# A change to a kernel

A Trainium2 kernel in raw Bass. Each change is traced through the code before it is run; then its result is given, and at the end why.

## The inputs

From the reference program:

~~~python
kernel_name = 'mk_conv_seq_d4_conv_nhwc512_r4_7338f1'
~~~

The reference program's inputs, by name, type and shape:

~~~text
x: float32 [8, 32, 32, 128]
L0_conv_gn_scale: float32 [128]
L0_conv_gn_bias: float32 [128]
L0_conv_w_qkv: float32 [128, 384]
L0_conv_w_out: float32 [128, 128]
L0_conv_b_out: float32 [128]
L1_conv_t: float32 [8]
L1_conv_gn_scale: float32 [128]
L1_conv_gn_bias: float32 [128]
L1_conv_w_qkv: float32 [128, 384]
L1_conv_b_qkv: float32 [384]
L1_conv_w_out: float32 [128, 128]
L1_conv_b_out: float32 [128]
L2_conv_ln_g: float32 [128]
L2_conv_ln_b: float32 [128]
L2_conv_Wq: float32 [128, 128]
L2_conv_bq: float32 [128]
L2_conv_Wk: float32 [128, 128]
L2_conv_bk: float32 [128]
L2_conv_Wv: float32 [128, 128]
L2_conv_bv: float32 [128]
L2_conv_Wp: float32 [128, 128]
L2_conv_bp: float32 [128]
L3_conv_gamma: float32 [128]
L3_conv_beta: float32 [128]
L3_conv_wq: float32 [128, 128]
L3_conv_bq: float32 [128]
L3_conv_wk: float32 [128, 128]
L3_conv_bk: float32 [128]
L3_conv_wv: float32 [128, 128]
L3_conv_bv: float32 [128]
L3_conv_wp: float32 [128, 128]
L3_conv_bp: float32 [128]
~~~

## The kernel

This version passes the check below. Parts that the changes do not touch are left out, as marked.

~~~python
from contextlib import ExitStack
import numpy as np
import concourse.bass as bass
from concourse import mybir
P = 128
IMAGES, TOKENS, CHANNELS = 8, 1024, 128
PAIR = 2
STAGES = 8
NEXT = STAGES
HEAD_STAGES = 4
HEADS, HD = 8, 16
GROUP = 4
KT = TOKENS // P
HALF = TOKENS // 2
# ... lines 15 to 22 stand in the diff
FULL_SCALE = float(CHANNELS) ** -0.5
GN_EPS, LN_EPS = 1e-5, 1e-3
# ... lines 25 to 34 left out
LN_STAGES = [4, 5]
NO_BANK = ("stats", "apply", "ln")
def layer_of(s):
    return s % STAGES // 2
def projections(s):
    return [(n, s) for n in ("k0", "k1", "q0", "q1", "v0", "v1")]
def head_chunks():
    at = {}
    def put(slot, *names):
        at.setdefault(slot, []).extend(names)
    put(2, ("in0", 1))
    put(3, ("in1", 1))
    for s in range(HEAD_STAGES):
# ... lines 48 to 54 left out
        else:
            for i, n in zip((5, 6, 7, 8, 9), ("turn0", "turn1", "ln", "back0", "back1")):
                put(a + i, (n, s + 1))
# ... lines 58 to 100 stand in the diff
    FIRST = [("in0", NEXT), ("in1", NEXT), ("stats", NEXT), ("gn1", NEXT), ("gn2", NEXT),
             ("apply", NEXT), *projections(NEXT)]
    def __init__(self, main, then):
        self.main, self.then = main, then
        self.heads, self.fulls, self.tiles = head_chunks(), full_chunks(then), tile_slots()
        self.order = []
# ... lines 107 to 171 stand in the diff
def attention_blocks(nc, x, weights, vectors, v_bias, averages, out):
    with ExitStack() as ctx:
# ... lines 174 to 184 left out
        qbias = sb("qbias", [P, 4])
# ... lines 186 to 191 left out
        hT = sb("hT", [P, PAIR, TOKENS])
        xtok = sb("xtok", [P, KT, CHANNELS])
        q32 = sb("q32", [P, PAIR, TOKENS])
        k32 = sb("k32", [P, PAIR, TOKENS])
        q_parts = sb("q_parts", [P, 3, 2, HALF], BF16)
        k_parts = sb("k_parts", [P, 3, 2, HALF], BF16)
        rest = sb("rest", [P, HALF])
# ... lines 199 to 203 left out
        o_turn = sb("o_turn", [P, 2, HALF // 32, 32])
        o_scale = sb("o_scale", [P, 2, HALF // 32, 32])
# ... lines 206 to 210 left out
        stats = sb("stats", [P, KT, nc.vector.BN_STATS_DIM])
# ... lines 212 to 217 left out
        gscale = sb("gscale", [P, 1])
        gshift = sb("gshift", [P, 2])
        neg_max1 = sb("neg_max1", [P, 4])
        sum1 = sb("sum1", [P, 4])
        inv1 = sb("inv1", [P, 4])
        qs = q_stack[:, :].rearrange("p (i a h t) -> p i a h t", i=PAIR, a=2, h=HEADS)
        ks = k_stack[:, :].rearrange("p (i a h t) -> p i a h t", i=PAIR, a=2, h=HEADS)
        p_full = probs[:, 0, :, :].rearrange("p (n a) k -> p n (a k)", n=2)
        pT_full = [q_stack[:, HEADS * TOKENS:].bitcast(F32).rearrange("p (k q) -> p k q", k=QT),
                   probs[:, 1:3, :, :].rearrange("p n (m a) k -> p (n m) (a k)", m=2)]
        ident = avg[:, 2 * P:3 * P]
        group_avg = {0: avg[:, 0:P], 1: avg[:, P:2 * P], 3: avg[:, P:2 * P]}
        def w_of(layer, n):
            return w[:, (3 * layer + n) * P:(3 * layer + n + 1) * P]
        def w_out(layer, g=0):
            n = 12 + (2 * layer + g if layer < 2 else 2 + layer)
            return w[:, n * P:(n + 1) * P]
        def vec_of(layer, n):
            return vec[:, 5 * layer + n:5 * layer + n + 1]
        pairs = psum("pairs", [P, 2, 2, HALF])
        outs = psum("outs", [P, HALF])
        work = psum("work", [P, WORK_BANKS, HALF])
        scratch = {n: nc.dram_tensor(f"{n}_scratch", [3, 2 * HEADS, HD, HALF], BF16, kind="Internal").ap()
# ... lines 241 to 245 left out
        bank_read = sem("bank_read")
# ... lines 247 to 257 left out
        shift_in = sem("shift_in")
        pair_full = sem("pair_full")
        exp_done = sem("exp_done")
        pv_done = sem("pv_done")
        o_turned = sem("o_turned")
# ... lines 263 to 267 left out
        f_exp = sem("f_exp")
        f_inv = sem("f_inv")
        f_norm = sem("f_norm")
        f_turned = sem("f_turned")
        f_copied = [sem("f_copied_lo"), sem("f_copied_hi")]
        f_pv = sem("f_pv")
        f_out = sem("f_out")
        y_stored = sem("y_stored")
        def run(plan, loads, stores):
            use = plan.use
            main, then = plan.main, plan.then
# ... lines 279 to 282 left out
            def x_of(s):
                return x_next[:, :] if s == NEXT else xT[:, s % 2, :]
            def tiles_of(half):
# ... lines 286 to 293 stand in the diff
                    def load_images():
                        for i, image in enumerate(loads):
                            sp.dma_start(xin[:, i, :, :], image).then_inc(image_loaded, 16)
                    def stack(s):
                        n_th = plan.head_stages.index(s)
                        for i, (n, parts) in enumerate((("k", k_parts), ("q", q_parts))):
                            sp.wait_ge(split, 12 * n_th + 6 * (i + 1))
                            for j in range(3):
                                to = scratch[n][j].rearrange("(a h) r t -> (h r) a t", a=2)
# ... lines 303 to 310 left out
                    def shift(r):
                        first = GROUP * (r // 2 % 2)
                        sp.wait_ge(bank_read, use["shift", r] + 1)
                        for j in range(SHIFT):
                            row = qs[STACK + j:STACK + j + 1, r // 4 % 2, r % 2, first:first + GROUP, :]
                            sp.dma_start(row.rearrange("o h (n q) -> o (h n) q", n=QT),
                                         shift_parts[:, j, :]).then_inc(shift_in, 16)
                    def store(i, image):
                        sp.wait_ge(bank_read, use["turned1", STAGES - PAIR + i] + 1)
                        sp.dma_start(image, result_of(i)).then_inc(y_stored, 16)
                    if not main:
                        load_images()
                        sp.dma_start(avg[:, :], averages).then_inc(setup_loads, 16)
                        sp.dma_start(vec[:, :], vectors).then_inc(setup_loads, 16)
# ... lines 325 to 346 stand in the diff
                def _(pool):
                    def inverse_root(s):
                        n = KT if s in LN_STAGES else 1
                        if s in LN_STAGES:
                            pool.wait_ge(ln_step, LN_STEPS * LN_STAGES.index(s) + 3)
                        else:
                            pool.wait_ge(bank_read, use["gn2", s] + 1)
# ... lines 354 to 366 stand in the diff
                        pool.wait_ge(split, done + 2)
                        nc.gpsimd.tensor_tensor(parts[:, 2, t, :], rest[:, :], parts[:, 1, t, :],
# ... lines 369 to 381 left out
                    for s in range(HEAD_STAGES):
# ... lines 383 to 389 left out
                        if s + 1 == HEAD_STAGES:
                            scale_outputs(4 * s)
# ... lines 392 to 402 stand in the diff
                    def chunk(name, s):
                        kind, half, layer = kind_of(name), half_of(name), layer_of(s)
                        if kind not in ("in", "turn", "back", "q", "k", "shift", "turned"):
                            return
                        cols = slice(HALF * half, HALF * (half + 1))
                        bank = bank_of(name, s)
                        by_token = bank.rearrange("p (j c) -> p j c", c=CHANNELS)
                        if kind == "shift" and s > plan.rounds[0]:
                            act.wait_ge(shift_in, 32 * plan.rounds.index(s))
                        act.wait_ge(bank_full, use[name, s] + 1)
                        if kind == "in":
                            nc.scalar.copy(x_of(s)[:, cols], bank).then_inc(bank_read, 1)
                        elif kind == "turn":
                            nc.scalar.copy(xtok[:, tiles_of(half), :], by_token).then_inc(bank_read, 1)
                        elif kind == "back":
                            nc.scalar.activation(hT[:, s % 2, cols], bank, ACT.Identity,
# ... lines 419 to 429 stand in the diff
                                                            bias=bias, scale=scale)
                            last.then_inc(bank_read, 1)
                        elif kind == "shift":
                            nc.scalar.copy(shift_parts[:, 0, :], bank[0:TILES // 2, 0:P]
                                           ).then_inc(shift_hi, 1)
                        elif kind == "turned":
                            nc.scalar.copy(result_of(s)[:, tiles_of(half), :], by_token
                                           ).then_inc(bank_read, 1)
                    def exp(u, n):
# ... lines 439 to 442 left out
                        nc.scalar.activation(probs[:, u % PROB_RING, 2 * n:2 * n + 2, :],
                                             pairs[:, t % 2, :, :], ACT.Exp, scale=HEAD_SCALE
                                             ).then_inc(exp_done, 1)
# ... lines 446 to 458 stand in the diff
                        act.wait_ge(qbias_ready, 4)
                        for kind, key in plan.order:
                            if kind == "chunk":
                                chunk(*key)
                        return
                    for slot in range(SLOTS):
                        exp(slot, 0)
# ... lines 466 to 497 stand in the diff
                        kind, half, layer = kind_of(name), half_of(name), layer_of(s)
                        cols = slice(HALF * half, HALF * (half + 1))
                        if s in plan.gn_stages:
                            step0 = GN_STEPS * plan.gn_stages.index(s)
                        if kind == "stats":
                            source = ("in1", s) if s in (1, NEXT) else ("out1", s - 2)
                            dve.wait_ge(bank_read, use[source] + 1)
# ... lines 505 to 524 left out
                        elif kind == "apply":
                            dve.wait_ge(rstd_ready, plan.stages.index(s) + 1)
                            nc.vector.tensor_tensor(gscale[:, :], rstd[:, 0:1], vec_of(layer, 0),
                                                    ALU.mult).then_inc(gn_step, 1)
                            dve.wait_ge(gn_step, step0 + 6)
                            nc.vector.tensor_tensor(gshift[:, 0:1], gmean[:, :], gscale[:, :], ALU.mult
                                                    ).then_inc(gn_step, 1)
                            dve.wait_ge(gn_step, step0 + 7)
# ... lines 533 to 539 stand in the diff
                            step0 = LN_STEPS * LN_STAGES.index(s)
                            dve.wait_ge(bank_read, use["turn1", s] + 1)
                            for j in range(KT):
                                last = nc.vector.bn_stats(stats[:, j, :], xtok[:, j, :])
                            last.then_inc(ln_step, 1)
                            dve.wait_ge(ln_step, step0 + 1)
                            for j in range(KT):
                                last = nc.vector.bn_aggr(mv[:, j, :], stats[:, j, :])
# ... lines 548 to 599 left out
                    def turn_outputs(r):
                        dve.wait_ge(pv_done, KT * (r + 1))
                        if r >= 2:
                            dve.wait_ge(o_scaled, r - 1)
                        nc.vector.transpose(o_turn[:, r % 2, :, :].rearrange("p b c -> p (b c)"),
                                            outs[:, :]).then_inc(o_turned, 1)
                        dve.wait_ge(o_turned, r + 1)
                        nc.vector.reciprocal(o_inv[:, r % 2, :], o_turn[:, r % 2, :, HD]
                                             ).then_inc(o_inverse, 1)
                    def turn_back(r):
                        half = slice(HALF * (r % 2), HALF * (r % 2 + 1))
                        dve.wait_ge(o_scaled, r + 1)
                        nc.vector.transpose(oT[:, r // 2 % 2, half],
                                            o_scale[:, r % 2, :, :].rearrange("p b c -> p (b c)")
                                            ).then_inc(o_ready, 1)
                    def full_max(n):
                        dve.wait_ge(f_scores, n + 1)
# ... lines 617 to 622 stand in the diff
                        nc.vector.memset(k_stack[STACK:STACK + SHIFT, :].bitcast(F32), TWO_ONES)
                        dve.wait_ge(setup_loads, 64)
                        for layer in range(4):
                            scale = 1.0 if layer < 2 else FULL_SCALE
                            nc.vector.tensor_scalar(qbias[:, layer:layer + 1], vec_of(layer, 2), scale,
                                                    None, ALU.mult).then_inc(qbias_ready, 1)
# ... lines 629 to 634 left out
                    for slot in range(SLOTS):
# ... lines 636 to 638 left out
                        if r >= 0 and slot % KT == (7 if r % 4 < 2 else 3):
                            turn_back(r)
                        for t in plan.tiles.get(slot, []):
# ... lines 642 to 688 stand in the diff
                        kind, half, layer = kind_of(name), half_of(name), layer_of(s)
                        if kind in NO_BANK:
                            return
                        cols = slice(HALF * half, HALF * (half + 1))
                        bank = bank_of(name, s)
                        wait_for_bank(("chunk", (name, s)))
                        if use[name, s] >= 1:
                            pe.wait_ge(bank_read, use[name, s])
# ... lines 697 to 702 left out
                        elif kind == "gn1":
                            pe.wait_ge(gn_step, GN_STEPS * plan.gn_stages.index(s) + 3)
                            last = nc.tensor.matmul(bank[:, 0:1], group_avg[layer], mv[:, 0, 0:1],
                                                    start=True, stop=True)
                        elif kind == "gn2":
                            pe.wait_ge(gn_step, GN_STEPS * plan.gn_stages.index(s) + 5)
                            last = nc.tensor.matmul(bank[:, 0:1], group_avg[layer], var_in[:, :],
                                                    start=True, stop=True)
                        elif kind in ("q", "k"):
# ... lines 712 to 723 stand in the diff
                            last = nc.tensor.transpose(bank[0:TILES // 2, 0:P], neg_max[:, s % 2, :],
                                                       ident)
                        elif kind == "out":
                            if s < HEAD_STAGES:
                                pe.wait_ge(o_ready, 4 * s + 2 + half + 1)
                                for g in range(2):
                                    last = nc.tensor.matmul(bank, w_out(layer, g), oT[:, g, cols],
                                                            start=g == 0, stop=g == 1)
                            else:
                                pe.wait_ge(f_out, 2 * (s - HEAD_STAGES) + half + 1)
# ... lines 734 to 740 stand in the diff
                                                           xT[:, s % 2, P * t:P * (t + 1)], ident)
                        elif kind == "back":
                            pe.wait_ge(ln_step, LN_STEPS * (LN_STAGES.index(s) + 1))
                            for j in range(QT):
                                last = nc.tensor.transpose(bank[:, P * j:P * (j + 1)],
                                                           xtok[:, QT * half + j, :], ident)
                        last.then_inc(bank_full, 1)
                    def score_tile(r, n):
                        i, head = r // 4 % 2, GROUP * (r // 2 % 2) + n // KT
                        t, keys = n // 2 % QT, n % 2
                        if n == 0 and r % 4 == 0:
                            stage = r // 4 if r < ROUNDS else NEXT
                            for name in "kq":
                                pe.wait_ge(stacked[name], 96 * (plan.head_stages.index(stage) + 1))
                        wait_for_bank(("tile", (r, n)))
                        nc.tensor.matmul(work[:, plan.bank["tile", (r, n)], :],
                                         qs[0:STACK, i, r % 2, head, P * t:P * (t + 1)],
                                         ks[0:STACK, i, keys, head, :],
# ... lines 759 to 766 stand in the diff
                            head = GROUP * (r // 2 % 2) + 2 * n + h
                            last = nc.tensor.matmul(
# ... lines 769 to 772 left out
                        last.then_inc(pair_full, 1)
                    def values(u):
                        r, key = u // KT, u % KT
                        pe.wait_ge(exp_done, 2 * (u + 1))
                        if key == 0 and r > 0:
                            pe.wait_ge(o_turned, r)
                        for h in range(GROUP):
                            last = nc.tensor.matmul(outs[2 * HD * h:2 * HD * (h + 1), :],
                                                    v_heads[:, r // 4 % 2, key,
                                                            GROUP * (r // 2 % 2) + h, :],
# ... lines 783 to 793 stand in the diff
                                                    q32[:, s % 2, P * t:P * (t + 1)],
# ... lines 795 to 805 stand in the diff
                        m = s - HEAD_STAGES
                        if k == 0:
                            copied = KT * m + (half + 1) * QT
# ... lines 809 to 815 stand in the diff
                                                start=k == 0, stop=k == KT - 1)
                        if k == KT - 1:
                            last.then_inc(f_pv, 1)
                    def do(kind, key):
                        if kind == "chunk":
                            chunk(*key)
                        elif kind == "tile":
                            score_tile(*key)
                        elif kind == "pair":
# ... lines 825 to 864 stand in the diff
        def images(tensor, first):
            return [image_at(tensor, first + i) for i in range(PAIR)]
        run(Plan(main=False, then=True), images(x, 0), [])
        with nc.Fori(0, IMAGES // PAIR - 1) as step:
            run(Plan(main=True, then=True), images(x, step * PAIR + PAIR), images(out, step * PAIR))
        run(Plan(main=True, then=False), [], images(out, IMAGES - PAIR))
# ... lines 871 to 912 left out
~~~

## The check

Each version is built for the chip and then run in the instruction-level simulator with its race detector on. The run must end, and the outputs must be finite and agree with the reference within bounds. A version can fail by a data race, a semaphore race, a deadlock, NaN or inf, wrong values, a read of memory that it has not written, or a refusal by the build. The simulator fills memory that was never written with NaN and refuses most reads of bytes that still belong to an earlier tile.

## Change 1, to the kernel above

~~~diff
--- before.py
+++ after.py
@@ -15,8 +15,10 @@
 QT = KT // 2
 ROUNDS = 4 * HEAD_STAGES
 SLOTS = KT * ROUNDS
+FULL_TILES = KT * (STAGES - HEAD_STAGES)
 TILES = GROUP * KT
 AHEAD = 3
+FIRST_ROUNDS = 2
 PROB_RING = 3
 WORK_BANKS = 3
 HEAD_SCALE = float(HD) ** -0.5
@@ -58,43 +60,51 @@
         for i, n in enumerate(projections(s + 1)):
             put(a + 9 + i, n)
     put(SLOTS - 4, ("out0", HEAD_STAGES - 1))
-    for r in range(1, ROUNDS):
-        put(KT * (r - 1) + (5 if r > 1 else 6), ("shift", r))
+    for r in range(FIRST_ROUNDS, ROUNDS):
+        put(KT * (r - 1) + 5, ("shift", r))
     return at
 def full_chunks(then):
     at = {}
     def put(s, t, *names):
         at.setdefault((s, t), []).extend(names)
     for s in range(HEAD_STAGES, STAGES):
-        if s > HEAD_STAGES:
-            put(s, 0, ("out0", s - 1))
-        put(s, 1 if s > HEAD_STAGES else 0, ("out1", s - 1))
         n = s + 1
-        if n in LN_STAGES:
+        if s == HEAD_STAGES:
+            put(s, 0.5, ("out1", s - 1))
             put(s, 1, ("turn0", n), ("turn1", n))
             put(s, 2, ("ln", n))
-            put(s, 3, ("back0", n), ("back1", n))
-        elif n < STAGES:
-            put(s, 2, ("stats", n), ("gn1", n))
-            put(s, 3, ("gn2", n), ("apply", n))
+            put(s, 3, ("back0", n))
+            put(s, 3.5, ("back1", n))
+        else:
+            put(s, 0, ("out0", s - 1))
+            put(s, 3, ("out1", s - 1))
+            if n < STAGES:
+                put(s, 3.5, ("stats", n))
+                put(s, 4, ("gn1", n))
+                put(s, 4.5, ("gn2", n))
+                put(s, 4.5, ("apply", n))
         if n < STAGES:
-            for i, c in enumerate(projections(n)):
-                put(s, 4 + i // 2, c)
+            for c, t in zip(projections(n), (5, 5, 5.5, 5.5, 6.5, 7.5)):
+                put(s, t, c)
     if then:
-        put(STAGES - 2, 6, ("in0", NEXT))
-        put(STAGES - 2, 7, ("in1", NEXT))
-        put(STAGES - 1, 0, ("stats", NEXT), ("gn1", NEXT))
-        put(STAGES - 1, 1, ("gn2", NEXT), ("apply", NEXT))
-        for i, c in enumerate(projections(NEXT)):
-            put(STAGES - 1, 2 + i // 2, c)
-    put(STAGES - 1, 5, ("turned0", STAGES - 2))
-    put(STAGES - 1, 6, ("turned1", STAGES - 2))
+        put(HEAD_STAGES, 6, ("in0", NEXT))
+        put(HEAD_STAGES, 7, ("in1", NEXT))
+        s = HEAD_STAGES + 1
+        put(s, 0, ("stats", NEXT))
+        put(s, 0.5, ("gn1", NEXT))
+        put(s, 1, ("gn2", NEXT), ("apply", NEXT))
+        for c, t in zip(projections(NEXT), (1.5, 2, 2, 2.5, 6, 7)):
+            put(s, t, c)
+        put(STAGES - 1, 5.5, ("shift", ROUNDS))
+    put(STAGES - 1, 4.5, ("turned0", STAGES - 2))
+    put(STAGES - 1, 5, ("turned1", STAGES - 2))
     return at
 def tile_slots():
     at = {}
-    for r in range(1, ROUNDS):
+    for r in range(FIRST_ROUNDS, ROUNDS):
         for n in range(TILES):
-            slot = KT * (r - 1) - AHEAD + n // GROUP if r > 1 else 6 * n // TILES
+            slot = KT * (r - 1) - AHEAD
+            slot = slot + n // GROUP if r > FIRST_ROUNDS else (slot + KT) * n // TILES
             at.setdefault(slot, []).append((r, n))
     return at
 class Plan:
@@ -107,65 +117,78 @@
         if main:
             for slot in range(SLOTS):
                 self.order += self.slot(slot)
-            for s in range(HEAD_STAGES, STAGES):
-                for t in range(KT):
-                    self.order.append(("turn", KT * (s - HEAD_STAGES) + t))
-                    self.order += [("chunk", c) for c in self.fulls.get((s, t), [])]
-            self.order += self.tail()
+            self.full_order = self.one_head()
+            self.order += self.full_order
         else:
             self.order += [("chunk", c) for c in self.FIRST]
-            self.order += [("tile", (ROUNDS, n)) for n in range(TILES)]
-            self.order.append(("chunk", ("shift", ROUNDS)))
-        self.stages = (list(range(1, STAGES)) if main else []) + [NEXT] * then
+            for r in self.next_rounds():
+                self.order += [("tile", (r, n)) for n in range(TILES)]
+                self.order.append(("chunk", ("shift", r)))
+        self.stages = (list(range(1, STAGES)) if main else [])
+        if then:
+            self.stages.insert(LN_STAGES[-1], NEXT)
         self.gn_stages = [s for s in self.stages if s not in LN_STAGES]
         self.head_stages = [s for s in self.stages if s < HEAD_STAGES or s == NEXT]
-        self.rounds = (list(range(1, ROUNDS)) if main else []) + [ROUNDS] * then
-        self.bank, self.before, self.use, held, turn = {}, {}, {}, {}, 0
+        self.rounds = (list(range(FIRST_ROUNDS, ROUNDS)) if main else []) + self.next_rounds()
+        self.bank, self.before, self.use, held, n = {}, {}, {}, {}, 0
         for item in self.order:
             kind, key = item
-            if kind == "chunk" and key[0] in NO_BANK or kind in ("pair", "values"):
+            if kind == "chunk" and key[0] in NO_BANK or kind not in ("chunk", "tile", "turn"):
                 continue
-            if kind == "turn":
-                banks = [0, 1]
-            elif not main or self.in_rounds(item):
-                banks = [turn % WORK_BANKS]
-                turn += 1
-            elif kind == "tile":
-                banks = [key[1] % 2]
-            else:
-                banks = [2]
-            self.bank[item] = banks[0]
-            self.before[item] = [held[b] for b in banks if b in held]
-            for b in banks:
-                held[b] = item
+            bank = n % WORK_BANKS
+            n += 1
+            self.bank[item], self.before[item] = bank, held.get(bank)
+            held[bank] = item
             if kind == "chunk":
                 self.use[key] = len(self.use)
-    def in_rounds(self, item):
-        kind, key = item
-        if kind == "tile":
-            return key[0] < ROUNDS
-        return any(key in c for c in self.heads.values())
+    def next_rounds(self):
+        return [ROUNDS + r for r in range(FIRST_ROUNDS)] if self.then else []
     def slot(self, slot):
         tiles = [("tile", t) for t in self.tiles.get(slot, [])]
         chunks = [("chunk", c) for c in self.heads.get(slot, [])]
         return [("pair", 2 * slot), *tiles[0:2], ("pair", 2 * slot + 1), *tiles[2:3],
                 ("values", slot - 1), *tiles[3:], *chunks]
-    def tail(self):
-        chunks = [("chunk", (n, STAGES - 1)) for n in ("out0", "out1", "turned0", "turned1")]
-        tiles = [("tile", (ROUNDS, n)) for n in range(TILES)] if self.then else []
-        order = []
-        for half in range(2):
-            for k in range(KT):
-                order += [("values", ("last", half, k)), *tiles[:1]]
-                tiles = tiles[1:]
-            if half == 1:
-                order.append(chunks[0])
-        for c in chunks[1:]:
-            order += [*tiles[:5], c]
-            tiles = tiles[5:]
-        order += tiles
-        if self.then:
-            order.append(("chunk", ("shift", ROUNDS)))
+    def one_head(self):
+        order = [("values", SLOTS - 1), ("outputs", ROUNDS - 1), ("scores", 0), ("back", ROUNDS - 1), ("scores", 1),
+                 ("norm", 0)]
+        tiles = [("tile", (r, n)) for r in self.next_rounds() for n in range(TILES)]
+        tiles_from = KT * 2 + 2
+        def take(n):
+            taken = tiles[:n]
+            del tiles[:n]
+            return taken
+        for n in range(FULL_TILES):
+            s, t = HEAD_STAGES + n // KT, n % KT
+            share = -(-len(tiles) // (FULL_TILES + 2 - n)) if n >= tiles_from else 0
+            order += [("turn", (n, 0)), ("turn", (n, 1))]
+            if n + 1 < FULL_TILES:
+                order.append(("norm", n + 1))
+            order += take(share // 4)
+            if n + 2 < FULL_TILES:
+                order.append(("scores", n + 2))
+            order += [("chunk", c) for c in self.fulls.get((s, t), [])]
+            if t >= QT:
+                steps = [(s, 0, 2 * (t - QT) + k) for k in range(2)]
+            elif s > HEAD_STAGES:
+                steps = [(s - 1, 1, k) for k in range(3 * t, min(3 * t + 3, KT))]
+            else:
+                steps = []
+            left = share - share // 4
+            for i, step in enumerate(steps):
+                order += [("value", step), *take(left // 3)]
+            order += [("chunk", c) for c in self.fulls.get((s, t + 0.5), [])]
+            if steps:
+                order += take(left - len(steps) * (left // 3))
+        s = STAGES - 1
+        order.append(("chunk", ("out0", s)))
+        for k in range(KT):
+            order += [("value", (s, 1, k)), *take(1)]
+            if k == 2:
+                order.append(("chunk", ("turned0", s)))
+        order += take(len(tiles))
+        order += [("chunk", ("out1", s))]
+        order += [("chunk", ("shift", r)) for r in self.next_rounds()[1:]]
+        order += [("chunk", ("turned1", s))]
         return order
     def tile_ordinal(self, r, n):
         return TILES * self.rounds.index(r) + n
@@ -286,8 +309,14 @@
                 return slice(QT * half, QT * (half + 1))
             def result_of(s):
                 return xtok[:, :, :] if s % 2 == 0 else hT[:, 1, :].rearrange("p (j c) -> p j c", j=KT)
-            def bank_of(name, s):
-                return work[:, plan.bank["chunk", (name, s)], :]
+            def h_of(s):
+                return xtok[:, :, :].rearrange("p j c -> p (j c)") if s == NEXT else hT[:, s % 2, :]
+            def whole_of(n, s):
+                if s == NEXT:
+                    return {"q": o_turn, "k": o_scale}[n][:, :, :, :].rearrange("p a b c -> p (a b c)")
+                return {"q": q32, "k": k32}[n][:, s % 2, :]
+            def bank_of(*chunk):
+                return work[:, plan.bank["chunk", chunk], :]
             with nc.Block() as block:
                 @block.sync
                 def _(sp):
@@ -325,22 +354,24 @@
                         sp.dma_start(w[:, :], weights).then_inc(setup_loads, 16)
                         sp.dma_start(vb[:, :, :], v_bias.partition_broadcast(P)).then_inc(setup_loads, 16)
                         stack(NEXT)
-                        shift(ROUNDS)
+                        for r in plan.rounds:
+                            shift(r)
                         sp.wait_ge(shift_in, 32 * len(plan.rounds))
                         return
                     if then:
                         sp.wait_ge(bank_read, use["in1", 1] + 1)
                         load_images()
-                    for r in range(1, ROUNDS):
+                    for r in range(FIRST_ROUNDS, ROUNDS):
                         if r % 4 == 3 and r // 4 + 1 < HEAD_STAGES:
                             stack(r // 4 + 1)
                         shift(r)
                     if then:
                         stack(NEXT)
-                    for i, image in enumerate(stores):
-                        store(i, image)
+                    store(0, stores[0])
+                    for r in plan.next_rounds():
+                        shift(r)
+                    store(1, stores[1])
                     if then:
-                        shift(ROUNDS)
                         sp.wait_ge(shift_in, 32 * len(plan.rounds))
                     sp.wait_ge(y_stored, 16 * PAIR)
                 @block.gpsimd
@@ -354,13 +385,13 @@
                         nc.gpsimd.tensor_tensor(rstd[:, 0:n], var_eps[:, 0:n], minus_half[:, 0:n],
                                                 ALU.pow).then_inc(rstd_ready, 1)
                     def split_half(s, name):
-                        whole, parts = (k32, k_parts) if name[0] == "k" else (q32, q_parts)
+                        whole, parts = whole_of(name[0], s), k_parts if name[0] == "k" else q_parts
                         t = half_of(name)
                         done = 12 * plan.head_stages.index(s) + 3 * ["k0", "k1", "q0", "q1"].index(name)
                         pool.wait_ge(bank_read, use[name, s] + 1)
                         if done:
                             pool.wait_ge(split, done)
-                        nc.gpsimd.tensor_tensor(rest[:, :], whole[:, s % 2, HALF * t:HALF * (t + 1)],
+                        nc.gpsimd.tensor_tensor(rest[:, :], whole[:, HALF * t:HALF * (t + 1)],
                                                 parts[:, 0, t, :], ALU.subtract).then_inc(split, 1)
                         pool.wait_ge(split, done + 1)
                         nc.gpsimd.tensor_copy(parts[:, 1, t, :], rest[:, :]).then_inc(split, 1)
@@ -392,11 +423,9 @@
                         scale_outputs(4 * s + 1)
                         scale_outputs(4 * s + 2)
                     scale_outputs(ROUNDS - 1)
-                    for s in range(HEAD_STAGES + 1, STAGES):
+                    for s in plan.stages[HEAD_STAGES:]:
                         inverse_root(s)
-                    if then:
-                        inverse_root(NEXT)
-                        for n, _ in projections(NEXT)[:4]:
+                        for n, _ in projections(NEXT)[:4] if s == NEXT else ():
                             split_half(NEXT, n)
                 @block.scalar
                 def _(act):
@@ -419,11 +448,11 @@
                                                  bias=vec_of(layer, 1), scale=vec_of(layer, 0)
                                                  ).then_inc(bank_read, 1)
                         elif kind in ("q", "k"):
-                            to, parts, bias, scale = (k32, k_parts, vec_of(layer, 3), 1.0)
+                            parts, bias, scale = k_parts, vec_of(layer, 3), 1.0
                             if kind == "q":
-                                to, parts, bias = q32, q_parts, qbias[:, layer:layer + 1]
+                                parts, bias = q_parts, qbias[:, layer:layer + 1]
                                 scale = 1.0 if layer < 2 else FULL_SCALE
-                            last = nc.scalar.activation(to[:, s % 2, cols], bank, ACT.Identity,
+                            last = nc.scalar.activation(whole_of(kind, s)[:, cols], bank, ACT.Identity,
                                                         bias=bias, scale=scale)
                             if s in plan.head_stages:
                                 last = nc.scalar.activation(parts[:, 0, half, :], bank, ACT.Identity,
@@ -446,13 +475,21 @@
                     def full_exp(n):
                         act.wait_ge(f_max, n + 1)
                         if n >= 2:
-                            act.wait_ge(f_turned, n - 1)
+                            act.wait_ge(f_turned, 2 * (n - 1))
                         nc.scalar.activation(p_full[:, n % 2, :],
                                              pairs[:, n % 2, :, :].rearrange("p a k -> p (a k)"), ACT.Exp,
                                              bias=neg_max1[:, n % 4:n % 4 + 1],
                                              accum_out=sum1[:, n % 4:n % 4 + 1]).then_inc(f_exp, 1)
-                    def full_out(m, half):
-                        act.wait_ge(f_pv, 2 * m + half + 1)
+                    def full_copy(n):
+                        act.wait_ge(f_turned, 2 * n + 1)
+                        m, t = n // KT, n % KT
+                        if m >= 1 and t % QT == 0:
+                            act.wait_ge(f_pv, 2 * m - 1 + t // QT)
+                        nc.scalar.copy(pT_full[0][:, :, P * t:P * (t + 1)],
+                                       work[:, plan.bank["turn", (n, 0)], :].rearrange(
+                                           "p (k q) -> p k q", q=P)).then_inc(f_copied[0], 1)
+                    def full_out(s, half):
+                        act.wait_ge(f_pv, 2 * (s - HEAD_STAGES) + half + 1)
                         nc.scalar.copy(oT[:, 0, HALF * half:HALF * (half + 1)], outs[:, :]
                                        ).then_inc(f_out, 1)
                     if not main:
@@ -466,32 +503,15 @@
                         exp(slot, 1)
                         for c in plan.heads.get(slot, []):
                             chunk(*c)
-                    full_exp(0)
-                    full_exp(1)
-                    for m, s in enumerate(range(HEAD_STAGES, STAGES)):
-                        for t in range(KT):
-                            n = KT * m + t
-                            if t == 6 and s + 1 < STAGES:
-                                full_out(m, 0)
-                            act.wait_ge(f_turned, n + 1)
-                            if t == 0 and m >= 1:
-                                act.wait_ge(f_pv, 2 * m)
-                            nc.scalar.copy(pT_full[0][:, :, P * t:P * (t + 1)],
-                                           work[:, 0, :].rearrange("p (k q) -> p k q", q=P)
-                                           ).then_inc(f_copied[0], 1)
-                            if t + 2 < KT:
-                                full_exp(n + 2)
-                            for c in plan.fulls.get((s, t), []):
-                                chunk(*c)
-                        if s + 1 < STAGES:
-                            full_exp(KT * (m + 1))
-                            full_out(m, 1)
-                            full_exp(KT * (m + 1) + 1)
-                    for kind, key in plan.tail():
+                    for kind, key in plan.full_order:
                         if kind == "chunk":
                             chunk(*key)
-                        elif kind == "values" and key[2] == KT - 1:
-                            full_out(STAGES - 1 - HEAD_STAGES, key[1])
+                        elif kind == "scores":
+                            full_exp(key)
+                        elif kind == "turn" and key[1] == 0:
+                            full_copy(key[0])
+                        elif kind == "value" and key[2] == KT - 1:
+                            full_out(key[0], key[1])
                 @block.vector
                 def _(dve):
                     def chunk(name, s):
@@ -533,7 +553,7 @@
                             nc.vector.tensor_tensor(gshift[:, 1:2], vec_of(layer, 1), gshift[:, 0:1],
                                                     ALU.subtract).then_inc(gn_step, 1)
                             dve.wait_ge(gn_step, step0 + 8)
-                            nc.vector.tensor_scalar(hT[:, s % 2, :], x_of(s), gscale[:, :],
+                            nc.vector.tensor_scalar(h_of(s), x_of(s), gscale[:, :],
                                                     gshift[:, 1:2], ALU.mult, ALU.add
                                                     ).then_inc(h_ready, 1)
                         elif kind == "ln":
@@ -617,6 +637,22 @@
                         nc.vector.tensor_reduce(neg_max1[:, n % 4:n % 4 + 1],
                                                 pairs[:, n % 2, :, :].rearrange("p a k -> p (a k)"),
                                                 AX_X, ALU.max, negate=True).then_inc(f_max, 1)
+                    def full_normalise(n):
+                        dve.wait_ge(f_exp, n + 1)
+                        nc.vector.reciprocal(inv1[:, n % 4:n % 4 + 1], sum1[:, n % 4:n % 4 + 1]
+                                             ).then_inc(f_inv, 1)
+                        dve.wait_ge(f_inv, n + 1)
+                        nc.vector.tensor_scalar(p_full[:, n % 2, :], p_full[:, n % 2, :],
+                                                inv1[:, n % 4:n % 4 + 1], None, ALU.mult
+                                                ).then_inc(f_norm, 1)
+                    def full_copy(n):
+                        dve.wait_ge(f_turned, 2 * n + 2)
+                        m, t = n // KT, n % KT
+                        if m >= 1 and t % QT == 0:
+                            dve.wait_ge(f_pv, 2 * m - 1 + t // QT)
+                        nc.vector.tensor_copy(pT_full[1][:, :, P * t:P * (t + 1)],
+                                              work[:, plan.bank["turn", (n, 1)], :].rearrange(
+                                                  "p (k q) -> p k q", q=P)).then_inc(f_copied[1], 1)
                     if not main:
                         nc.vector.memset(minus_half[:, :], -0.5)
                         nc.vector.memset(v_heads[:, :, :, :, HD:2 * HD], 1.0)
@@ -642,47 +678,30 @@
                             tile_maximum(*t)
                         for c in plan.heads.get(slot, []):
                             chunk(*c)
-                    turn_outputs(ROUNDS - 1)
-                    full_max(0)
-                    turn_back(ROUNDS - 1)
-                    full_max(1)
-                    for m, s in enumerate(range(HEAD_STAGES, STAGES)):
-                        for t in range(KT):
-                            n = KT * m + t
-                            dve.wait_ge(f_exp, n + 1)
-                            nc.vector.reciprocal(inv1[:, n % 4:n % 4 + 1], sum1[:, n % 4:n % 4 + 1]
-                                                 ).then_inc(f_inv, 1)
-                            dve.wait_ge(f_inv, n + 1)
-                            nc.vector.tensor_scalar(p_full[:, n % 2, :], p_full[:, n % 2, :],
-                                                    inv1[:, n % 4:n % 4 + 1], None, ALU.mult
-                                                    ).then_inc(f_norm, 1)
-                            if t + 2 < KT:
-                                full_max(n + 2)
-                            dve.wait_ge(f_turned, n + 1)
-                            if t == 0 and m >= 1:
-                                dve.wait_ge(f_pv, 2 * m)
-                            nc.vector.tensor_copy(pT_full[1][:, :, P * t:P * (t + 1)],
-                                                  work[:, 1, :].rearrange("p (k q) -> p k q", q=P)
-                                                  ).then_inc(f_copied[1], 1)
-                            for c in plan.fulls.get((s, t), []):
-                                chunk(*c)
-                        if s + 1 < STAGES:
-                            full_max(KT * (m + 1))
-                            full_max(KT * (m + 1) + 1)
-                    for kind, key in plan.tail():
+                    for kind, key in plan.full_order:
                         if kind == "chunk":
                             chunk(*key)
                         elif kind == "tile":
                             tile_maximum(*key)
+                        elif kind == "scores":
+                            full_max(key)
+                        elif kind == "norm":
+                            full_normalise(key)
+                        elif kind == "turn" and key[1] == 1:
+                            full_copy(key[0])
+                        elif kind == "outputs":
+                            turn_outputs(key)
+                        elif kind == "back":
+                            turn_back(key)
                 @block.tensor
                 def _(pe):
                     def wait_for_bank(item):
-                        for kind, key in plan.before[item]:
+                        if plan.before[item] is not None:
+                            kind, key = plan.before[item]
                             if kind == "tile":
                                 pe.wait_ge(tile_max, plan.tile_ordinal(*key) + 1)
                             elif kind == "turn":
-                                pe.wait_ge(f_copied[0], key + 1)
-                                pe.wait_ge(f_copied[1], key + 1)
+                                pe.wait_ge(f_copied[key[1]], key[0] + 1)
                             elif item[0] != "chunk":
                                 pe.wait_ge(bank_read, use[key] + 1)
                     def chunk(name, s):
@@ -712,12 +731,12 @@
                             if s in plan.gn_stages:
                                 pe.wait_ge(h_ready, plan.gn_stages.index(s) + 1)
                             last = nc.tensor.matmul(bank, w_of(layer, "qk".index(kind)),
-                                                    hT[:, s % 2, cols], start=True, stop=True)
+                                                    h_of(s)[:, cols], start=True, stop=True)
                         elif kind == "v":
                             for j in range(QT):
                                 t = QT * half + j
                                 last = nc.tensor.matmul(bank[:, P * j:P * (j + 1)],
-                                                        hT[:, s % 2, P * t:P * (t + 1)], w_of(layer, 2),
+                                                        h_of(s)[:, P * t:P * (t + 1)], w_of(layer, 2),
                                                         start=True, stop=True)
                         elif kind == "shift":
                             pe.wait_ge(max_ready, plan.rounds.index(s) + 1)
@@ -734,7 +753,7 @@
                                 last = nc.tensor.matmul(bank, w_out(layer), oT[:, 0, cols],
                                                         start=True, stop=True)
                         elif kind in ("turn", "turned"):
-                            pe.wait_ge(bank_read, use["out1", s - 2 if kind == "turn" else s] + 1)
+                            pe.wait_ge(bank_read, use[f"out{half}", s - 2 if kind == "turn" else s] + 1)
                             for j in range(QT):
                                 t = QT * half + j
                                 last = nc.tensor.transpose(bank[:, P * j:P * (j + 1)],
@@ -759,8 +778,8 @@
                                          start=True, stop=True).then_inc(tile_full, 1)
                     def pair(u, n):
                         t, r, key = 2 * u + n, u // KT, u % KT
-                        if key == 0 and n == 0 and r >= 1:
-                            pe.wait_ge(shift_in, 32 * r)
+                        if key == 0 and n == 0 and r >= FIRST_ROUNDS:
+                            pe.wait_ge(shift_in, 32 * (plan.rounds.index(r) + 1))
                         if t >= 2:
                             pe.wait_ge(exp_done, t - 1)
                         for h in range(2):
@@ -783,11 +802,13 @@
                                                     probs[:, u % PROB_RING, h, :],
                                                     start=key == 0, stop=key == KT - 1)
                         last.then_inc(pv_done, 1)
-                    def full_scores(s, t):
-                        n = KT * (s - HEAD_STAGES) + t
+                    def full_scores(n):
+                        s, t = HEAD_STAGES + n // KT, n % KT
                         if t == 0:
                             pe.wait_ge(bank_read, use["q1", s] + 1)
-                        if n >= 2:
+                        if n < 2:
+                            pe.wait_ge(exp_done, 2 * SLOTS - 1 + n)
+                        else:
                             pe.wait_ge(f_exp, n - 1)
                         for half in range(2):
                             last = nc.tensor.matmul(pairs[:, n % 2, half, :],
@@ -795,11 +816,13 @@
                                                     k32[:, s % 2, HALF * half:HALF * (half + 1)],
                                                     start=True, stop=True)
                         last.then_inc(f_scores, 1)
-                    def full_turn(n):
+                    def full_turn(n, half):
                         pe.wait_ge(f_norm, n + 1)
-                        wait_for_bank(("turn", n))
-                        for k in range(KT):
-                            last = nc.tensor.transpose(work[:, k // QT, P * (k % QT):P * (k % QT + 1)],
+                        wait_for_bank(("turn", (n, half)))
+                        for j in range(QT):
+                            k = QT * half + j
+                            last = nc.tensor.transpose(work[:, plan.bank["turn", (n, half)],
+                                                            P * j:P * (j + 1)],
                                                        p_full[:, n % 2, P * k:P * (k + 1)], ident)
                         last.then_inc(f_turned, 1)
                     def full_value(s, half, k):
@@ -809,7 +832,9 @@
                             pe.wait_ge(f_copied[0], copied)
                             pe.wait_ge(f_copied[1], copied)
                             pe.wait_ge(bank_read, use["v1", s] + 1)
-                            if 2 * m + half >= 1:
+                            if 2 * m + half == 0:
+                                pe.wait_ge(o_turned, ROUNDS)
+                            else:
                                 pe.wait_ge(f_out, 2 * m + half)
                         last = nc.tensor.matmul(outs[:, :], v_full[:, s % 2, k, :],
                                                 pT_full[k // QT][:, k % QT, HALF * half:HALF * (half + 1)],
@@ -825,40 +850,16 @@
                             pair(key // 2, key % 2)
                         elif kind == "values" and key != -1:
                             values(key)
+                        elif kind == "scores":
+                            full_scores(key)
+                        elif kind == "turn":
+                            full_turn(*key)
+                        elif kind == "value":
+                            full_value(*key)
                     if not main:
                         pe.wait_ge(setup_loads, 64)
-                        for kind, key in plan.order:
-                            do(kind, key)
-                        return
-                    for slot in range(SLOTS):
-                        for kind, key in plan.slot(slot):
-                            do(kind, key)
-                    values(SLOTS - 1)
-                    pe.wait_ge(exp_done, 2 * SLOTS)
-                    full_scores(HEAD_STAGES, 0)
-                    full_scores(HEAD_STAGES, 1)
-                    for s in range(HEAD_STAGES, STAGES):
-                        for t in range(KT):
-                            full_turn(KT * (s - HEAD_STAGES) + t)
-                            if t + 2 < KT:
-                                full_scores(s, t + 2)
-                            for c in plan.fulls.get((s, t), []):
-                                chunk(*c)
-                            if t == 5 and s + 1 < STAGES:
-                                if s == HEAD_STAGES:
-                                    pe.wait_ge(o_turned, ROUNDS)
-                                for k in range(KT):
-                                    full_value(s, 0, k)
-                        if s + 1 < STAGES:
-                            full_scores(s + 1, 0)
-                            for k in range(KT):
-                                full_value(s, 1, k)
-                            full_scores(s + 1, 1)
-                    for kind, key in plan.tail():
-                        if kind == "values":
-                            full_value(STAGES - 1, key[1], key[2])
-                        else:
-                            do(kind, key)
+                    for kind, key in plan.order:
+                        do(kind, key)
             nc.all_engine_barrier(sems_to_clear=range(loop_sems[0].num, loop_sems[-1].num + 1))
         def image_at(tensor, n):
             return tensor[bass.ds(n, 1)].rearrange("o (p j) c -> (o p) j c", j=KT)
~~~

### Trace

1. Inventory in diff order.
- Constants: `FULL_TILES` = 32, `FIRST_ROUNDS` = 2.
- `head_chunks`, `full_chunks`, `tile_slots`: rounds 0 and 1 come from the preceding run, half-step keys appear, and the NEXT chunks move to stages 4 and 5.
- `Plan`: one order for all engines, `work` banks rotate mod 3, NEXT is inserted in `stages`, and `one_head` replaces `tail`.
- `h_of`, `whole_of`: NEXT uses `xtok`, `o_turn`, `o_scale`.
- SP: shifts 16 and 17, with store 0 before them.
- Pool: NEXT after stage 5.
- ACT and DVE: turn copies split, with `f_turned` now 2 per n.
- PE: `wait_for_bank`, shift wait, `full_scores`, `full_turn`, `full_value`, `do`.

2. Stage lists. `self.stages.insert(LN_STAGES[-1], NEXT)` puts 8 at index 5: [1,2,3,4,5,8,6,7]. Pool takes `plan.stages[HEAD_STAGES:]` = [5,8,6,7]. `gn_stages` = [1,2,3,8,6,7]. In the DVE order, NEXT stats stands at (5,0) and apply at (5,1); stage 6 stats stands at (5,3.5), stage 7 at (6,3.5). The counts on `gn_step`, `h_ready` and `rstd_ready` match. In the first run the list is [8]; in the last it is [1..7].

3. Does Pool stall the rest by splitting NEXT before `inverse_root(6)`? The splits need q1(NEXT) read, at (5,2.5). gn2(6) comes at (5,4.5). Every split dependency is earlier in the common order, so no cycle forms.

4. Tiles of the head part. For r=2, `slot` = 8-3 = 5, and `(5 + 8) * n // 32` gives slots 0..12, at most 3 per slot. r=3 starts at 13. shift(2) sits at slot 13 after all its tiles, and round 2 pairs begin at slot 16 with `shift_in` >= 32*(0+1). Rounds 0 and 1 need no wait: the earlier run ends on `sp.wait_ge(shift_in, 32 * len(plan.rounds))` and the barrier.

5. Are all 32 tiles of round 16 issued before shift(16) at (7,5.5)? PE would otherwise block on `max_ready` for ever. 64 tiles, starting at n=18, share = ceil(len/(34-n)).
- n=18: 4, left 60. n=19 is t=3, where `range(9, 8)` is empty, so only share//4 = 1 is taken, left 59.
- n=20,21,22: 5 each, left 44. n=23: 4, left 40. n=24,25: 4 each, left 32. Round 16 is complete here.
- n=26: left 28. n=27 (t=3): 1, left 27. n=28: 22. n=29: 17, n=30: 12, n=31: 8.
- The tail takes 8 single tiles, leaving 0, before shift(17). Both shifts follow their tiles.

6. Stacking for NEXT. Tile (16,0) at n=18 waits `stacked` >= 96*4. SP issues `stack(NEXT)` after shift(15) and before `store(0)`, and its splits end near (5,3). It writes image 0 of `q_stack`, columns 0..8191 (2*8*512); `pT_full[0]` starts at `HEADS * TOKENS` = 8192. The regions are disjoint. Stage 3 pairs use image 1. Rounds 8 to 11, the last readers of image 0, lie earlier in the PE order.

7. SP against ACT. SP issues store(0) after turned1(6) at (7,5), then shift(16), whose chunk is at (7,5.5). ACT at shift(17) waits `shift_in` >= 32*15, which shift(16) supplies; shift(17) follows. store(1) waits on the last chunk. No cycle. The first run uses rounds [16,17]: SP shift(16) needs only its chunk, then ACT's 32*1 opens.

8. Bank rotation. Each bank user has one predecessor, `held.get(bank)`. Turn (n,0) is freed by `f_copied[0]`, turn (n,1) by `f_copied[1]`, both at n+1. Tiles use `tile_max`. A chunk after a chunk needs `pe.wait_ge(bank_read, use[name, s])`, meaning all earlier chunks are read, which also orders the increments from ACT and DVE. ACT reads half 0 and DVE half 1 in different banks. No two engines share one unsynchronised.

9. Turn pipeline. ACT `full_copy(n)` waits 2n+1, DVE waits 2n+2. The Trainium skill states that matmuls complete in program order, so these counts identify the half. exp(2) waits `f_turned` >= 2, both halves of turn 0, before rewriting `p_full[0]`; exp(31) waits 60, turns 0..29. scores(n) waits `f_exp` >= n-1, freeing pairs n%2. For n=0, `exp_done` >= 255 covers exp 254; for n=1, 256 covers exp 255. norm(n+1) needs exp(n+1), which was listed earlier.

10. pT reuse. At n=8 (m=1, t=0) the copy waits `f_pv` >= 1, so half 0 of stage 4 is consumed before its columns change. At n=12 it waits 2; half 1 ran at n=8..10 (k 0-2, 3-5, 6-7). value(s,0,0) at t=4 waits copies 8m+4, and half 1 waits 8m+8, already produced. At m=3, half 1 waits 32.

11. `outs` and `oT`. First use waits `o_turned` >= 16, later ones `f_out` >= 2m+half. full_out(s,1) falls at (s+1,2), out1(s) at (s+1,3), and out0(s) at (s+1,0) follows full_out(s,0) at (s,7). The overwrite of `oT` half 0 depends on PE values issued after out0. Closed by the `f_pv` wait. For out1(3), `back` of round 15 is listed before it on DVE, giving `o_ready` 16.

12. Could the borrowed buffers be live? `xtok`: back1(5) reads it at (4,3.5), NEXT apply writes at (5,1) after rstd, which follows gn2 on PE; v1(NEXT) reads at (5,7) and turned0(6) writes at (7,4.5). `o_turn` and `o_scale`: round 15's readers precede `o_ready` 16, hence out1(3), hence k0(NEXT) at (5,1.5). Sizes agree: 2*16*32 = 1024 columns. Pool reads them through `whole_of` before the end barrier. Whether `scale_outputs` relies on preset columns of `o_scale` is in lines left out.

13. Other reads. q32 and k32 of image 0 are written for stage 6 from (5,5) on, after scores(7) was issued at n=5. scores(8) at n=6 waits q1(5), read at (4,5.5). hT[:,1] is free for turned0(7) since v1(7) ran at (6,7.5). turn0 now waits only out0, and its transposes read only half 0 columns of `xT`. `xin` is reloaded after in1(1), well before (4,6). The reader of `x_next` in the `out` chunk is not printed; stage 0's output occurs in the head part.

14. Last run: `next_rounds()` is empty, so shares are 0, no shift(16) is put, and both stores still run. The new operands are fp32 SBUF views and raise no engine rule.

15. Weighing: counts, orders and reuse all close in the printed lines. The riskiest new access is NEXT's q and k in `o_turn` and `o_scale`, closed by out1(3)'s wait on `o_ready` 16. Some risk stays in unprinted lines such as `tile_maximum`. The forecast is that the version passes.

Verdict before the run: it passes the check (chance of passing: 84 in 100).

### Result

The version passed the check.

## Why change 1 passed

A near version deadlocked:

~~~text
DeadlockException: Deadlock detected!
simulate(): machine quiescent with 50 timeline(s) still parked — deadlock:
  core 0 I-1861: parked on SemWait { wait: SyncWait { sync_type: semaphore, id: 103, ant_name: Some("bank_full"), wait_mode: sem_ge_imm, wait_value: Some(105), wait_reg: None }, receive_overhead_ns: 8 }
  core 0 I-3588: parked on SemWait { wait: SyncWait { sync_type: semaphore, id: 114, ant_name: Some("tile_full"), wait_mode: sem_ge_imm, wait_value: Some(508), wait_reg: None }, receive_overhead_ns: 7 }
[cut]
~~~

From that version to this one:

~~~diff
--- before.py
+++ after.py
@@ -754,5 +754,5 @@
                                                         start=True, stop=True)
                         elif kind in ("turn", "turned"):
-                            pe.wait_ge(bank_read, use["out1", s - 2 if kind == "turn" else s] + 1)
+                            pe.wait_ge(bank_read, use[f"out{half}", s - 2 if kind == "turn" else s] + 1)
                             for j in range(QT):
                                 t = QT * half + j
~~~

In `one_head`'s tail the order is `out0` of stage 7, then values k = 0, 1, 2 with one tile each, then `("chunk", ("turned0", s))`, and only later `("chunk", ("out1", s))`. PE follows that order. The passing line waits on `use[f"out{half}", ...]`, so `turned0` of stage 7 needs only `out0`, issued earlier. Its transposes read columns 0 to 511 of `xT`, which `out0` supplies, so the shorter wait is also sufficient.

The near version waits there on `out1` of stage 7. PE would issue that chunk only after the wait, so it blocks itself.

The message fits. With `then` true there are 14*32 + 64 = 512 tiles. The tail holds the last 8, and three are issued before `turned0`, giving 507; the parked wait is `tile_full` 508, likely DVE. Counting the banked chunks, with the left-out head lines placing each stage's usual chunks, gives 103 before the tail. `out0` is the 104th and `turned0` the 105th, matching `bank_full` 105, likely ACT. PE's own parked wait is in the cut part.

The rule comes from the code: one engine's in-order stream cannot wait for an increment that depends on its own later instruction.

On a chip. No chip run of this version is shown, and a pass in the simulator leaves that open.

The trace in hindsight. The forecast was right. The deciding check was made only in part: step 13 says "turn0 now waits only out0, and its transposes read only half 0 columns", which shows the wait is sufficient. No step sets `turned0` of stage 7 against `out1` of stage 7, which follows it in the tail, so the place most exposed to deadlock was not named. Steps 5 and 7 cover tile and shift order there; step 5's "n=31: 8" recounts correctly and fits the 508 in the message. Step 12 left `scale_outputs`, step 13 the reader of `x_next`, and step 15 `tile_maximum` to unprinted lines; the pass settles these for the checker.

To carry over. When a change moves a chunk ahead of another in an engine's issue order, check that no wait in it is for an increment that depends on that engine's own later instruction, in the tail as well as in the loop, and that the narrower wait still covers the columns read.
